# A change to a kernel

A Trainium2 kernel in raw Bass. Each change is traced through the code before it is run; then its result is given, and at the end why.

## The inputs

From the reference program:

~~~python
kernel_name = 'mk_xattn_ffn_d1_seqx_r2_db2d44'
~~~

The reference program's inputs, by name, type and shape:

~~~text
x: float32 [32, 512, 512]
ctx_1024: float32 [32, 512, 512]
L0_xattn_Wq: float32 [512, 512]
L0_xattn_bq: float32 [512]
L0_xattn_Wk: float32 [512, 512]
L0_xattn_bk: float32 [512]
L0_xattn_Wv: float32 [512, 512]
L0_xattn_bv: float32 [512]
L0_ffn_gate_weight: float32 [8, 512]
L0_ffn_ln_gamma: float32 [512]
L0_ffn_ln_beta: float32 [512]
L0_ffn_wi: float32 [8, 512, 2048]
L0_ffn_wo: float32 [8, 2048, 512]
L0_ffn_conf_w1: float32 [256, 512]
L0_ffn_conf_b1: float32 [256]
L0_ffn_conf_w2: float32 [1, 256]
L0_ffn_conf_b2: float32 [1]
L0_ffn_comp_w: float32 [1, 512]
L0_ffn_comp_b: float32 [1]
~~~

## The kernel

This version passes the check below. Parts that the changes do not touch are left out, as marked.

~~~python
import concourse.bass as bass
import numpy as np
from concourse import mybir
from contextlib import ExitStack
P = 128
BATCH, SEQ, DIM = 32, 512, 512
ROWT = SEQ // P
CB = DIM // P
EXPERTS, INNER = 8, 2048
CAPACITY = 2 * (4 * 1024) // EXPERTS
SLOTS = EXPERTS * CAPACITY
META = 8
# ... lines 13 to 18 left out
STEPS = HALF // P
# ... lines 20 to 75 left out
class Chain:
    def __init__(self, engine, sem, per):
        self.engine, self.sem, self.per = engine, sem, per
    def begin(self, round_, done=0):
        self.base, self.n = round_ * self.per, done
    def step(self, ins):
        self.n += 1
        ins.then_inc(self.sem, 1)
        return self.n
    def wait(self, n=None):
        self.engine.wait_ge(self.sem, self.base + (self.n if n is None else n))
    def end(self):
        assert self.n == self.per, (self.n, self.per)
def wait(engine, sem, value):
    if not isinstance(value, int) or value > 0:
        engine.wait_ge(sem, value)
def xattn_moe_kernel(nc, x, ctx_in, ctx_back, wq, wk, wv, bq, bk, bv, gate, gamma, beta, wi, wo, out):
# ... lines 93 to 111 left out
    with outer:
        def sem(name):
            return outer.enter_context(nc.semaphore(name))
        eye = outer.enter_context(nc.sbuf_tensor("eye", [P, P], f32))
# ... lines 116 to 118 left out
        with ExitStack() as mem:
# ... lines 120 to 127 left out
            inv = sb("inv", [P, 2, 2, 256])
# ... lines 129 to 144 left out
                          inv_dim=1.0 / DIM, minus_inv_dim=-1.0 / DIM, centre=MAP_CENTRE, slope=-0.1 * R_MAP, level=1.0 - 0.1 * 0.5 + 0.1 * MAP_TOP)
            const = {n: sb(n, [P, ROWT]) for n in values}
            bias16 = sb("bias16", [16, 3, 4, 8])
            running = sb("running", [P, EXPERTS])
            x_in, c_in = (w[:].rearrange("p a (b n) -> p (a b) n", n=DIM) for w in w_raw)
            c_back = sb("c_back", [P, DIM])
            c_tick = sb("c_tick", [1, 1])
            x_res = sb("x_res", [P, ROWT, DIM])
            q_rows = x_in
# ... lines 154 to 159 stand in the diff
            s1, s2 = ([sb(f"{n}_{i}", [P, 2, 4, P]) for i in (0, 1)] for n in ("s1", "s2"))
            tri32, ones32 = s2[0][:, 0, 0], s2[0][:, 0, 1]
            prod = sb("prod", [P, 4, 2, DIM])
            kv_raw = prod[:].rearrange("p (w a) b n -> p w (a b) n", w=2)
            r_spec = sb("r_spec", [P, 2, 2, 4, P])
            q_raw = r_spec[:].rearrange("p a s c e -> p (a s) (c e)")
            real_row = sb("real_row", [65, 2, DIM])
            real_in = sb("real_in", [16, 3, 2, 4, 8])
            real_t = sb("real_t", [16, 2, 4, 4, 8])
# ... lines 169 to 188 left out
            pair = [pb(f"pair{i}", [P, 2, 512]) for i in (0, 1)]
            xt_ps = [pb(f"xt_ps{i}", [P, 512]) for i in (0, 1)]
            even_ps, odd_ps = pb("even_ps", [P, 512]), pb("odd_ps", [P, 512])
# ... lines 192 to 217 left out
            inv_mm, unfold = sem("inv_mm"), sem("unfold")
# ... lines 219 to 221 left out
            logit_ev, logit_ready = sem("logit_ev"), sem("logit_ready")
            route, exp_done, rank_mm = sem("route"), sem("exp_done"), sem("rank_mm")
            real_step = sem("real_step")
            SUMS, STAT1, STAT2, CONV, HAM, UNF, ROUTE, REAL = 8, 15, 12, 12, 30, 8, 13, 15
# ... lines 226 to 233 left out
            def on(b):
                return not isinstance(b, int) or 0 <= b < BATCH
            def seq(v, b):
                return v[bass.ds(b, 1), :, :].rearrange("a (t p) n -> p (a t) n", p=P)
            with nc.Block() as block:
                @block.sync
                def _(sp):
                    early = set()
                    def first_call(f, b):
                        known = isinstance(b, int) and (f, b) in early
                        if isinstance(b, int):
                            early.add((f, b))
                        return not known
                    def load_x(b):
                        if not on(b) or isinstance(b, int) and b < 2:
# ... lines 249 to 258 left out
                    def load_c(b):
                        if not on(b) or isinstance(b, int) and b < 2:
# ... lines 261 to 263 left out
                    def real_out(b):
# ... lines 265 to 268 left out
                        if last_sequence(b):
                            sp.wait_ge(qf_ready, BATCH * FOLD)
                            sp.wait_ge(cf_ready, BATCH * FOLDS_C)
                            for k in range(2):
                                load_weights(sp, w_raw, raw_in, wi, wo, 0, k)
                    def real_spread(b):
# ... lines 275 to 279 left out
                        if isinstance(b, int) and b == 0:
# ... lines 281 to 289 left out
                    def real_store(b):
# ... lines 291 to 297 left out
                        if isinstance(b, int) and b == 0:
                            clear(2)
                            clear(3)
                    def load_res(b):
                        if not first_call(load_res, b):
                            return
                        if not on(b) or isinstance(b, int) and b < 1:
                            return
                        if last_sequence(b):
                            sp.wait_ge(f1_mm, b * 8 + 4)
                            sp.dma_start(residual(b), seq(x, b)).then_inc(last_res_loaded, 16)
                        else:
                            sp.wait_ge(base_stored, b * 16)
                            sp.dma_start(residual(b), seq(x, b)).then_inc(res_loaded, 16)
                    def store(b):
                        if not on(b):
                            return
                        if isinstance(b, int) and b == BATCH - 2:
# ... lines 316 to 319 left out
                        sp.dma_start(seq(out, b), residual(b)).then_inc(base_stored, 16)
# ... lines 321 to 330 left out
                    for dst, src in ((signs[:].rearrange("p a b c -> p (a b c)"), c_sgn),
# ... lines 332 to 336 left out
                                     (inv[:].rearrange("p a b c -> p (a b c)"), c_inv),
# ... lines 338 to 344 left out
                    sp.dma_start(residual(0), seq(x, 0)).then_inc(res_loaded, 16)
# ... lines 346 to 364 left out
                    for b in range(30, BATCH + 5):
                        body(b)
                    sp.wait_ge(base_stored, 16 * BATCH)
                    for sent in scattered:
                        sp.wait_ge(sent, 32 * BATCH)
                @block.tensor
                def _(pe):
                    def dft(b, w, u):
                        if not on(b):
                            return
                        if isinstance(b, int) and b == 0 and w == 0 and u == 0:
# ... lines 376 to 384 left out
                        ps = xt_ps[u % 2]
                        even = ps[:, 0:256].rearrange("p (s h j) -> p h s j", s=2, h=2)
# ... lines 387 to 390 left out
                        for t in range(2):
                            if w == 0:
                                last = nc.tensor.matmul(ps[:, 256 + t * P:256 + (t + 1) * P], folded[:, 1, t, u * P:(u + 1) * P],
# ... lines 394 to 396 left out
                            last = nc.tensor.matmul(ps[:, 256:512], folded[:, 1, t, u * P:(u + 1) * P], fwd_o[:, t],
                                                    start=False, stop=True,
                                            skip_group_check=True)
                        last.then_inc(f1_mm, 1)
                    def remove_high(b, w, u):
                        if not on(b):
                            return
                        if isinstance(b, int) and b == 0 and w == 0 and u == 0:
# ... lines 405 to 408 left out
                    def project(b, k, s):
# ... lines 410 to 412 left out
                        first = isinstance(b, int) and b == 0
# ... lines 414 to 423 left out
                        for c in range(CB):
                            if k == 0 and s == 0:
                                pe.wait_ge(f1_low, b * 8 + 4 + c + 1)
                            for n, (spec, w) in enumerate(terms):
                                last = nc.tensor.matmul(pair[k % 2][:, s, :],
# ... lines 429 to 431 left out
                        if s == 1:
                            last.then_inc(f2_mm, 1)
                    def gate_sums():
                        pe.wait_ge(setup_v, 11)
                        for c in range(CB):
                            nc.tensor.matmul(even_ps[:, 0:EXPERTS], ones32, gate_b[:, c, :], start=(c == 0), stop=(c == CB - 1))
                        for c in range(CB):
                            last = nc.tensor.matmul(odd_ps[:, 0:EXPERTS], ones32, gate_g[:, c, :], start=(c == 0), stop=(c == CB - 1))
                        last.then_inc(setup_mm, 1)
                    def inverse(b, t, tile):
                        if not on(b):
                            return
                        if t == 0 and tile == 0:
                            if isinstance(b, int) and b == 0:
                                pe.wait_ge(setup_v, SETUP)
                            pe.wait_ge(ham, b * HAM + HAM_E)
                            pe.wait_ge(real_stored, b * 16 + 16)
                            if on(b - 1):
# ... lines 450 to 462 stand in the diff
                    def turn(b, p, t):
                        if not on(b):
                            return
                        pe.wait_ge(unfold, b * UNF + TILE_DONE[t])
                        if t < 2 and on(b + 2):
                            pe.wait_ge(f1_low, (b + 2) * 8 + 7 + t)
                        else:
                            pe.wait_ge(g_ev, b * 4 + t - 1)
                        for c in range(CB):
                            last = nc.tensor.transpose(xt_ps[t % 2][:, c * P:(c + 1) * P],
                                                       rows[p][:, t, c * P:(c + 1) * P], eye[:])
                        last.then_inc(g_mm, 1)
                    def logits(b, h):
                        if not on(b):
                            return
                        pe.wait_ge(g_ev, b * 4 + 2 * h + 2)
                        if h == 0:
                            pe.wait_ge(unfold, b * UNF + UNF)
                        for c in range(CB):
                            last = nc.tensor.matmul(even_ps[32 * c:32 * c + 32, h * 256:h * 256 + 256], gate_w[:, c, :],
                                                    x_tok_t[:, :, c, :], start=True, stop=True, tile_position=(0, 32 * c))
                        last.then_inc(logit_mm, 1)
                    def logits_turn(b):
# ... lines 486 to 491 stand in the diff
                                                    start=True, stop=True)
                        last.then_inc(logit_ready, 1)
                    def ranks(b):
# ... lines 495 to 502 stand in the diff
                                         start=True, stop=True, skip_group_check=True)
                        for t in range(ROWT + 1):
                            o = odd_ps[:, t * EXPERTS:(t + 1) * EXPERTS]
                            for u in range(t):
                                last = nc.tensor.matmul(o, ones[:], onehot[:, u, :], start=False, stop=True,
                                                        skip_group_check=True)
                            if t < ROWT:
                                nc.tensor.matmul(o, tri[:], onehot[:, t, :], start=False, stop=True,
                                                 skip_group_check=True)
                        last.then_inc(rank_mm, 1)
                    def body(b, p):
# ... lines 514 to 533 left out
                        turn(b - 3, 1 - p, 0)
                        project(b - 1, 0, 1)
                        turn(b - 3, 1 - p, 1)
# ... lines 537 to 540 left out
                        turn(b - 3, 1 - p, 2)
                        turn(b - 3, 1 - p, 3)
                        logits(b - 3, 0)
                        project(b - 1, 3, 0)
                        logits(b - 3, 1)
# ... lines 546 to 549 left out
                        project(b - 1, 4, 1)
                        project(b - 1, 5, 0)
                        project(b - 1, 5, 1)
                        dft(b, 0, 1)
                    for b in range(6):
                        body(b, b % 2)
                    with pe.Fori(6, 30, 2) as b:
                        body(b, 0)
                        body(b + 1, 1)
# ... lines 559 to 573 stand in the diff
                @block.scalar
                def _(act):
                    def high_query():
                        nc.scalar.activation(w_qh[:], q_raw, ACT.Copy).then_inc(scaled, 1)
                    def high_weights():
                        for n, high in enumerate((w_kh, w_vh)):
                            nc.scalar.activation(high[:], kv_raw[:, n], ACT.Copy, scale=memory_scale()).then_inc(scaled, 1)
                    def row_sum(b, n, t, src, into, ready, read, sums, unused):
                        if n == 0:
# ... lines 583 to 604 left out
                    def sums_x2(b, p):
                        if not on(b):
                            return
                        for n in range(ROWT):
                            t = (0, 2, 1, 3)[n] if last_sequence(b) else n
                            if last_sequence(b):
                                act.wait_ge(unfold, b * UNF + TILE_DONE[t])
                            row_sum(b, n, t, rows[p], sum2, (unfold, b * UNF + TILE_DONE[t] if last_sequence(b) else b * UNF + UNF),
# ... lines 613 to 640 left out
                    def spectrum_high(b, w, u):
                        if not on(b):
                            return
                        if isinstance(b, int) and b == 0 and u == 0:
# ... lines 645 to 653 left out
                    def spectrum_low(b, w, u):
# ... lines 655 to 658 left out
                        if isinstance(b, int) and b == 0 and w == 1 and u == 3:
                            high_weights()
                    def real_part(b, k):
# ... lines 662 to 665 left out
                        xz = pair[k % 2][:].rearrange("p s (h l e) -> p s h l e", h=2, l=2)[:, :, :, 1]
                        nc.scalar.activation(turned[k % 2][:, 0], xz[:, 1], ACT.Copy, scale=-1.0).then_inc(re_ready, 1)
                        nc.scalar.activation(turned[k % 2][:, 1], xz[:, 0], ACT.Copy).then_inc(re_ready, 1)
                    def real_bin(b, k):
# ... lines 670 to 674 left out
                        nc.scalar.activation(real_row[32 * k:32 * k + 1], pair[k % 2][0:1, :, :], ACT.Copy).then_inc(real_ev, 1)
                    def base_of(b, p):
# ... lines 677 to 679 left out
                        for t in range(ROWT):
                            nc.scalar.activation(residual(b)[:, t, :], rows[p][:, t, 0:DIM], ACT.Identity,
# ... lines 682 to 693 left out
                    def logits_out(b):
# ... lines 695 to 697 left out
                        nc.scalar.activation(parts, even_ps[:], ACT.Copy).then_inc(logit_ev, 1)
                    def exps(b):
                        if not on(b):
                            return
                        act.wait_ge(route, b * ROUTE + 4)
# ... lines 703 to 751 left out
                    for b in range(30, BATCH + 2):
                        body(b, b % 2)
                    end = BATCH - 1
                    sums_x2(end, 1)
                    squares_x2(end, 1, 0, ROWT)
                    logits_out(end)
                    base_of(end, 1)
                    exps(end)
                @block.gpsimd
                def _(pool):
# ... lines 762 to 776 left out
                    def stats1(b):
# ... lines 778 to 785 left out
                        c.step(tv(a, var, k["eps"], ALU.add)); c.wait()
# ... lines 787 to 791 left out
                    def start1(b):
# ... lines 793 to 798 left out
                        c.step(tv(e, map_e[:], k["one"], ALU.add)); c.wait()
                        c.step(tv(map_s[:], e, k["minus_one"], ALU.pow))
                    def scales1(b):
# ... lines 802 to 808 left out
                        c.step(tv(v, v, k["level"], ALU.add)); c.wait()
# ... lines 810 to 812 left out
                        c.end()
                    def stats2(b, p):
# ... lines 815 to 824 left out
                        c.step(tv(a, var, k["eps"], ALU.add)); c.wait()
# ... lines 826 to 828 left out
                        c.step(tv(v2, v2, k["eps"], ALU.add)); c.wait()
                        c.step(tv(n2, v2, k["minus_half"], ALU.pow)); c.wait()
                        c.step(tv(a2, rstd, n2, ALU.mult))
                        c.step(tv(s1_, rstd, k["one"], ALU.add)); c.wait()
                        c.step(tv(nb, neg, rstd, ALU.mult))
                        c.step(tv(nb2, neg, a2, ALU.mult))
                        c.end()
                    def real_bins(b):
                        if not on(b):
                            return
                        if isinstance(b, int) and b == 0:
                            pool.wait_ge(consts_in, 16 * SETUP_DMAS)
                            ts(bias16[:], bias16[:], float(SEQ), 0.0, ALU.mult, ALU.add).then_inc(zeroed, 1)
                            pool.wait_ge(zeroed, ZEROED)
                        wait(pool, unfold, (b - 1) * UNF + 1)
# ... lines 844 to 847 left out
                        c.step(tv(real_in[:, :, 0], real_in[:, :, 0], bias16[:], ALU.add)); c.wait()
                        left = real_in[:, 0]
                        for which, to in ((1, real_u), (2, real_p)):
# ... lines 851 to 863 left out
                            c.step(tv(pairs[:, :, 0:4:2], pairs[:, :, 0:4:2], pairs[:, :, 1:4:2], ALU.add)); c.wait()
                            c.step(tv(to[:].rearrange("q s k e -> q s (k e)"), pairs[:, :, 0], pairs[:, :, 2], ALU.add))
# ... lines 866 to 868 left out
                        c.end()
                    def add_rows(b):
# ... lines 871 to 875 left out
                        nc.gpsimd.dma_start(c_in[:, 0:2], seq(ctx_in, b)[:, 2:4], accum_op=ALU.add).then_inc(c_summed, 16)
                    def scatter(b, p):
                        if not on(b):
                            return
                        if isinstance(b, int) and b == 0:
                            pool.wait_ge(slots_clear, 64)
                        pool.wait_ge(route, b * ROUTE + ROUTE)
                        pool.wait_ge(base_ready, b * 4 + 4)
                        tv(token[:], token[:], k["seq"], ALU.add).then_inc(token_next, 1)
# ... lines 885 to 909 left out
                    for b in range(30, BATCH + 5):
                        body(b, b % 2)
                @block.vector
                def _(dve):
                    v = nc.vector
                    setup = Chain(dve, setup_v, SETUP)
                    hc, uc, ro = Chain(dve, ham, HAM), Chain(dve, unfold, UNF), Chain(dve, route, ROUTE)
                    def fold_again(b, src, dst, ready):
                        dve.wait_ge(ready, b * FOLD + 2)
                        v.tensor_tensor(dst[:, 0, 0], src[:, 0], src[:, 1], ALU.add).then_inc(ready, 1)
                        v.tensor_tensor(dst[:, 0, 1], src[:, 0], src[:, 1], ALU.subtract).then_inc(ready, 1)
                    def folds_q(b, part):
                        if on(b):
                            if part == 0:
                                dve.wait_ge(q_ready, b * 4 + 4)
                                wait(dve, f1_mm, b * 8)
                                v.tensor_tensor(q_fold[:, 1], q_rows[:, 0:2], q_rows[:, 2:4], ALU.subtract).then_inc(qf_ready, 1)
                            elif part == 1:
                                v.tensor_tensor(q_rows[:, 0:2], q_rows[:, 0:2], q_rows[:, 2:4], ALU.add).then_inc(qf_ready, 1)
                            else:
                                fold_again(b, q_rows, q_fold, qf_ready)
                        if isinstance(b, int) and b == 0 and part == 2:
                            gate_parts()
                            low_weights()
                    def folds_c(b):
                        if on(b):
                            if isinstance(b, int) and b == 0:
# ... lines 937 to 939 left out
                            v.scalar_tensor_tensor(c_in[:, 2], c_in[:, 2], -2.0, c_in[:, 0], ALU.mult, ALU.add).then_inc(cf_ready, 1)
                            v.tensor_tensor(c_in[:, 3], c_in[:, 3], c_back[:], ALU.subtract).then_inc(cf_ready, 1)
                            wait(dve, f1_mm, b * 8 - 4)
                            v.tensor_tensor(c_fold[:, 0, 0], c_in[:, 0], c_in[:, 1], ALU.add).then_inc(cf_ready, 1)
                            v.tensor_tensor(c_fold[:, 0, 1], c_in[:, 0], c_in[:, 1], ALU.subtract).then_inc(cf_ready, 1)
                            dve.wait_ge(cf_ready, b * FOLDS_C + 2)
                            v.scalar_tensor_tensor(c_fold[:, 1, 0], c_in[:, 3], paired[:, 0:1], c_in[:, 2], ALU.mult, ALU.add).then_inc(cf_ready, 1)
                            v.scalar_tensor_tensor(c_fold[:, 1, 1], c_in[:, 2], paired[:, 1:2], c_in[:, 3], ALU.mult, ALU.add).then_inc(cf_ready, 1)
                    def low_weights():
                        dve.wait_ge(scaled, 1)
                        v.tensor_tensor(w_ql[:], q_raw, w_qh[:].bitcast(f32), ALU.subtract).then_inc(w_split, 1)
                        for n, (high, low) in enumerate(((w_kh, w_kl), (w_vh, w_vl))):
                            dve.wait_ge(scaled, n + 2)
                            v.scalar_tensor_tensor(low[:], kv_raw[:, n], memory_scale(), high[:].bitcast(f32),
                                                   ALU.mult, ALU.subtract).then_inc(w_split, 1)
                        dve.wait_ge(w_split, 3)
                    def gate_parts():
# ... lines 957 to 959 left out
                        setup.step(v.tensor_scalar(empty[:, 0, DIM:DIM + 1].bitcast(i32), token[:, 0:1], 0.0,
                                                   float(BATCH * SEQ), ALU.mult, ALU.add))
# ... lines 962 to 966 left out
                    def gate_means():
                        dve.wait_ge(setup_mm, 1)
                        setup.step(v.tensor_copy(gate_c[:], even_ps[:, 0:EXPERTS]))
                        setup.step(v.tensor_scalar(gate_m[:], odd_ps[:, 0:EXPERTS], 1.0 / DIM, None, ALU.mult))
                        setup.wait()
                        setup.step(v.tensor_tensor(gate_g, gate_g, bass.AP(gate_m[:].tensor, gate_m[:].offset, [list(gate_m[:].ap[0]), [0, CB], [1, EXPERTS]]), ALU.subtract))
                        setup.end()
                        setup.wait()
                    def convert(b, k):
                        if not on(b):
                            return
                        if isinstance(b, int) and b == 0 and k == 1:
# ... lines 979 to 990 left out
                        wy = pair[k % 2][:].rearrange("p s (h l e) -> p s h l e", h=2, l=2)[:, :, :, 0]
                        i_xz = turned[k % 2][:]
                        last = dst[:, 0, 3:4, :]
                        d_c = bass.AP(last.tensor, last.offset, [list(last.ap[0]), [4 * P, 2], [-P, 2], [1, P]])
                        v.tensor_tensor(dst[:, :, 0:2, :], wy, i_xz, ALU.add).then_inc(conv, 1)
                        v.tensor_tensor(d_c, wy, i_xz, ALU.subtract).then_inc(conv, 1)
# ... lines 997 to 1022 left out
                    def sums(b, k, part):
# ... lines 1024 to 1027 left out
                        if part == 0:
                            hc.wait(n0 + 1)
                            hc.step(v.tensor_tensor(prod[:, 0], prod[:, 0], prod[:, 1], ALU.subtract))
                        elif part == 1:
                            hc.wait(n0 + 2)
                            hc.step(v.tensor_tensor(prod[:, 2], prod[:, 2], prod[:, 3], ALU.add))
                        elif part == 2:
                            hc.wait()
                            hc.step(v.tensor_tensor(l[:, :, 1:3, :], blocks(1, 3), blocks(3, 3), ALU.add))
                        else:
                            hc.step(v.tensor_tensor(l[:, :, 0:4:3, :], blocks(0, 7), blocks(2, 3), ALU.subtract))
                    def back_to_parts(b, tile):
                        if not on(b):
                            return
                        wait(dve, inv_mm, b * 4 - 1 + tile)
# ... lines 1043 to 1048 left out
                        hc.step(v.tensor_tensor(r[:, :, :, 0], s[:, :, 0:2, :], both, ALU.add))
                        hc.step(v.tensor_tensor(r[:, 0, :, 1], s[:, 1, 0:2, :], d_c[1], ALU.subtract))
                        hc.step(v.tensor_tensor(r[:, 1, :, 1], d_c[0], s[:, 0, 0:2, :], ALU.subtract))
                        if tile == 1:
                            hc.end()
                    def add_even(b, p, t):
                        if not on(b):
                            return
                        uc.begin(b, t * 4)
                        if t == 0:
                            if last_sequence(b):
                                dve.wait_ge(last_res_loaded, 16)
                            else:
                                dve.wait_ge(res_loaded, b * 16 + 16)
                            wait(dve, scattered[p], (b - p) * 32)
                            wait(dve, base_ready, (b - 1) * 4)
# ... lines 1065 to 1082 stand in the diff
                        if not on(b):
                            return
                        ro.begin(b, part)
                        if part == 0:
                            dve.wait_ge(logit_ready, b + 1)
                            dve.wait_ge(stat2, b * STAT2 + STAT2)
                            wait(dve, rank_mm, b)
                            wait(dve, route, b * ROUTE)
                            lg = odd_ps[:, LOGITS:LOGITS + ROWT * EXPERTS].rearrange("p (t e) -> p t e", t=ROWT)
                            a2 = rows[p][:, :, DIM + 2:DIM + 3]
                            ro.step(v.tensor_tensor(logit[:], lg, a2.broadcast_to([P, ROWT, EXPERTS]), ALU.mult))
                            return
                        ro.wait()
                        if part == 1:
                            ro.step(v.tensor_tensor(logit[:], logit[:], bass.AP(gate_c[:].tensor, gate_c[:].offset, [list(gate_c[:].ap[0]), [0, ROWT], [1, EXPERTS]]), ALU.add))
                        elif part == 2:
                            ro.step(v.tensor_reduce(top[:], logit[:], AX.X, ALU.max))
                        elif part == 3:
                            ro.step(v.tensor_tensor(over[:], logit[:], top[:].unsqueeze(2).broadcast_to([P, ROWT, EXPERTS]), ALU.subtract))
                        elif part == 4:
                            ro.step(v.scalar_tensor_tensor(cand[:], over[:], 0.0, iota8[:], ALU.is_ge, ALU.mult))
                        elif part == 5:
                            ro.step(v.tensor_reduce(first[:], cand[:], AX.X, ALU.min))
                        else:
                            ro.step(v.tensor_tensor(onehot[:], iota8[:], first[:].unsqueeze(2).broadcast_to([P, ROWT, EXPERTS]), ALU.is_equal))
                    def last_block(t):
                        end = BATCH - 1
                        dve.wait_ge(g_mm, end * 4 + t + 1)
                        if t < 2:
                            dve.wait_ge(logit_ready, end)
                        else:
                            dve.wait_ge(logit_mm, end * 2 + 1)
                        v.tensor_copy(x_tok_t[:, t % 2].rearrange("p c e -> p (c e)"), xt_ps[t % 2][:]).then_inc(g_ev, 1)
                    def place(b, p, part):
# ... lines 1117 to 1119 left out
                        if part == 0:
# ... lines 1121 to 1125 left out
                            ro.step(v.tensor_copy(running[:], odd_ps[:, ROWT * EXPERTS:(ROWT + 1) * EXPERTS]))
                        elif part == 1:
                            rk = odd_ps[:, 0:ROWT * EXPERTS].rearrange("p (t e) -> p t e", t=ROWT)
                            ro.step(v.tensor_tensor(picked[:], rk, onehot[:], ALU.mult))
                        elif part == 2:
                            ro.wait()
                            ro.step(v.tensor_reduce(rank[:], picked[:], AX.X, ALU.add))
                        else:
                            ro.wait()
                            ro.step(v.scalar_tensor_tensor(slot_i[p][:], rank[:], float(EXPERTS), first[:], ALU.mult, ALU.add))
                            ro.end()
                    def body(b, p):
# ... lines 1138 to 1141 left out
                        choose(b - 4, p, 0)
                        sums(b - 2, 1, 0)
                        choose(b - 4, p, 1)
                        sums(b - 2, 1, 1)
                        choose(b - 4, p, 2)
                        sums(b - 2, 1, 2)
                        choose(b - 4, p, 3)
                        sums(b - 2, 1, 3)
                        choose(b - 4, p, 4)
                        folds_q(b - 1, 0)
                        choose(b - 4, p, 5)
                        folds_q(b - 1, 1)
                        choose(b - 4, p, 6)
# ... lines 1155 to 1173 left out
                        products(b - 2, 4, 1)
                        convert(b - 1, 0)
                        sums(b - 2, 4, 0)
                        sums(b - 2, 4, 1)
                        sums(b - 2, 4, 2)
                        sums(b - 2, 4, 3)
                        folds_c(b)
                        convert(b - 1, 1)
                        products(b - 2, 5, 0)
# ... lines 1183 to 1190 stand in the diff
                    for b in range(7):
                        body(b, b % 2)
                    with dve.Fori(7, 29, 2) as b:
                        body(b, 1)
                        body(b + 1, 0)
                    for b in range(29, BATCH + 2):
# ... lines 1197 to 1213 stand in the diff
                        place(end, 1, part)
        experts(nc, outer, slots, eye, gam, bet, w_raw, raw_in, wi, wo, out)
def load_weights(sp, w_raw, raw_in, wi, wo, e, k):
    raw = w_raw[k % 2]
    for h in range(2):
        at = h * HALF + k * P
        sp.dma_start(raw[:, 0, h * 512:(h + 1) * 512].rearrange("p (c n) -> p c n", c=CB),
                     wi[bass.ds(e, 1), :, at:at + P].rearrange("a (c p) n -> p (a c) n", p=P)).then_inc(raw_in[k % 2], 16)
    sp.dma_start(raw[:, 1].rearrange("p (h n) -> p h n", h=2),
                 wo[bass.ds(e, 1)].rearrange("a (h k p) n -> k p (a h) n", h=2, p=P)[k]).then_inc(raw_in[k % 2], 16)
def experts(nc, outer, slots, eye, gam, bet, w_raw, raw_in, wi, wo, out):
# ... lines 1225 to 1228 left out
    with ExitStack() as mem:
# ... lines 1230 to 1272 left out
        def on(q):
            return not isinstance(q, int) or 0 <= q < LAST
        def group_on(n):
            return not isinstance(n, int) or 0 <= n < EXPERTS * 2
        with nc.Block() as block:
            @block.sync
            def _(sp):
# ... lines 1280 to 1288 left out
                def weights(q, e, k):
                    if isinstance(q, int) and q < 2:
# ... lines 1291 to 1309 left out
            def _(pool):
# ... lines 1311 to 1313 left out
                def store(e, g):
# ... lines 1315 to 1317 left out
                    nc.gpsimd.tensor_tensor(tally[:], tally[:], unit[:], ALU.add).then_inc(tallied, 1)
                    for t in range(GT):
                        nc.gpsimd.indirect_dma_start(
                            out.rearrange("b s n -> (b s) n"),
                            bass.IndirectOffsetOnAxis(ap=meta[g][:, t, 0:1].bitcast(u32), axis=0),
                            res[:, t, :], None, bounds_check=BATCH * SEQ - 1, oob_is_err=False).then_inc(mixed_stored, 16)
# ... lines 1324 to 1330 left out
            def _(pe):
# ... lines 1332 to 1336 left out
                def turn(n, c, q):
                    if not group_on(n):
                        return
                    first = isinstance(n, int) and n == 0
                    if not first:
                        pe.wait_ge(normed_ready, n * GT + GT)
                    if not first:
                        wait(pe, tok_ready, n * CB + c)
                        pe.wait_ge(fifth_ready, q + 1)
                    bank = out_ps[c] if first else v_bank
                    for t in range(GT):
                        if first and c == 0:
                            pe.wait_ge(normed_ready, t + 1)
                        last = nc.tensor.transpose(bank[:, t * P:(t + 1) * P], normed[:, t, c * P:(c + 1) * P], eye[:])
                    last.then_inc(tr_mm, 1)
                def product(dst, q, i, a, b, start=False):
                    g, w = i // STEPS, i % 2
                    for k in range(2):
                        for x, y in ((wi_h, tok_h), (wi_l, tok_h), (wi_h, tok_l)):
                            last = nc.tensor.matmul(dst, x[w][:, a, k, :], y[g][:, b, k, :],
                                                    start=start and k == 0 and x is wi_h and y is tok_h, stop=False,
                                                    skip_group_check=True)
                    return last
                def first_products(q, n, i):
                    if not on(q):
                        return
                    opening = isinstance(q, int) and q == 0
# ... lines 1364 to 1377 left out
                def sixth_product(q, i):
                    if not on(q):
                        return
                    if isinstance(q, int) and q == 0:
# ... lines 1382 to 1394 left out
                def down(q, n, i, t):
# ... lines 1396 to 1405 left out
                    for h, block in enumerate(((C11, C21), (C12, C22))[t // 2]):
# ... lines 1407 to 1410 left out
                        last = nc.tensor.matmul(out_ps[t][:], ah, ol, start=False, stop=(j == STEPS - 1 and h == 1))
                    last.then_inc(out_mm, 1)
                def step(e, i):
                    q = e * 16 + i
                    j, n = i % STEPS, e * 2 + i // STEPS
                    before, early = (i - 1) % 16, (i - 2) % 16
                    n_early = e * 2 + (i - 2) // STEPS
                    first_products(q, n, i)
                    if q - 1 >= CLOSED:
                        last_product(q - 1, before)
                    down(q - 2, n_early, early, 0)
                    if on(q) and 1 <= j <= CB:
                        turn(n + 1, j - 1, q)
                    sixth_product(q, i)
                    second_product(q, i)
                    down(q - 2, n_early, early, 1)
                    late_products(q, i)
                    if q < CLOSED:
                        last_product(q, i)
                    down(q - 2, n_early, early, 2)
                    down(q - 2, n_early, early, 3)
                mark_banks()
                for c in range(CB):
                    turn(0, c, 0)
# ... lines 1435 to 1440 left out
            def _(act):
                def norm(n, g):
                    if not group_on(n):
                        return
                    first = isinstance(n, int) and n == 0
# ... lines 1446 to 1455 left out
                def affine(n, c):
# ... lines 1457 to 1461 left out
                    bank = out_ps[c] if isinstance(n, int) and n == 0 else v_bank
                    nc.scalar.activation(tok32[:, c, :], bank[:], ACT.Identity, bias=bet[:, c:c + 1],
                                         scale=gam[:, c:c + 1]).then_inc(tok_ready, 1)
                def tokens_high(n, g, part):
                    if not group_on(n):
                        return
                    if part == 0:
                        act.wait_ge(tok_ready, n * CB + (4 if isinstance(n, int) and n == 0 else 2))
                        wait(act, p4_mm, (n - 1) * STEPS)
                        nc.scalar.activation(tok_h[g][:, B21:B22 + 1], halves(tok32[:, 0:2, :]), ACT.Copy).then_inc(tok_high, 1)
                    elif part == 1:
# ... lines 1473 to 1557 left out
                def residual(n, g, tiles):
                    if not group_on(n):
                        return
                    wait(act, mixed_stored, n * 64)
                    for t in tiles:
                        nc.scalar.activation(res[:, t, :], got[g][:, t, 0:DIM], ACT.Identity,
                                             bias=got[g][:, t, DIM + 5:DIM + 6],
                                             scale=got[g][:, t, DIM + 4:DIM + 5]).then_inc(res_ready, 1)
                def step(e, i):
                    q = e * 16 + i
                    j, g, n = i % STEPS, i // STEPS, e * 2 + i // STEPS
                    before, after = (i - 1) % 16, (i + 1) % 16
                    seed_x(q, i)
                    keep_fifth(q, i)
                    inner_high(q - 1, before, 0)
                    gelu_21(q - 1)
                    inner_high(q - 1, before, 1)
                    if q > 0:
                        weights_high(q + 1, after)
                    seed_w(q, i)
                    gelu_11(q)
                    weight_sums_high(q + 1, after)
                    down_weights_high(q + 1, after)
                    gelu_22(q)
                    gelu_12(q)
                    if not on(q):
                        return
                    if j == 0:
                        norm(n + 1, 1 - g)
                    if 1 <= j <= CB:
                        affine(n + 1, j - 1)
                    if j == 3:
                        tokens_high(n + 1, 1 - g, 0)
                    if j == 4:
                        residual(n, g, (0, 1, 2))
                    if j == 5:
                        tokens_high(n + 1, 1 - g, 1)
                        tokens_high(n + 1, 1 - g, 2)
                        residual(n, g, (3,))
                    if j == 6:
                        tokens_high(n + 1, 1 - g, 3)
# ... lines 1599 to 1614 left out
            def _(dve):
# ... lines 1616 to 1618 left out
                def affine_first(c):
                    dve.wait_ge(tr_mm, c + 1)
                    v.tensor_scalar(tok32[:, c, :], out_ps[c][:], gam[:, c:c + 1], bet[:, c:c + 1],
                                    ALU.mult, ALU.add).then_inc(tok_ready, 1)
                def tokens_add(n):
# ... lines 1624 to 1629 left out
                    v.tensor_tensor(t1, b12, b11, ALU.subtract).then_inc(tok_added, 1)
                    v.tensor_tensor(t3, b22, b12, ALU.subtract).then_inc(tok_added, 1)
                    dve.wait_ge(tok_added, n * 4 + 1)
                    v.tensor_tensor(t2, b22, t1, ALU.subtract).then_inc(tok_added, 1)
                    dve.wait_ge(tok_added, n * 4 + 3)
                    v.tensor_tensor(t4, b21, t2, ALU.subtract).then_inc(tok_added, 1)
                def tokens_low(n, g, part):
# ... lines 1637 to 1641 left out
                    elif part == 1:
# ... lines 1643 to 1647 left out
                    v.tensor_tensor(low, src, high.bitcast(f32), ALU.subtract).then_inc(tok_low, 1)
                def weights_add(q, i, part):
# ... lines 1650 to 1654 left out
                    if part == 0:
# ... lines 1656 to 1660 left out
                        v.tensor_tensor(s1, a21, a22, ALU.add).then_inc(w_added, 1)
                        v.tensor_tensor(s3, a11, a21, ALU.subtract).then_inc(w_added, 1)
                    else:
                        dve.wait_ge(w_added, q * 4 + 1)
                        v.tensor_tensor(s2, s1, a11, ALU.subtract).then_inc(w_added, 1)
                        dve.wait_ge(w_added, q * 4 + 3)
                        v.tensor_tensor(s4, a12, s2, ALU.subtract).then_inc(w_added, 1)
                def weights_low(q, i):
# ... lines 1669 to 1671 left out
                    v.tensor_tensor(wi_l[i % 2][:, 0:3].rearrange("p b k n -> p (b k n)"), w_raw[i % 2][:, 0, 0:768],
                                    wi_h[i % 2][:, 0:3].rearrange("p b k n -> p (b k n)").bitcast(f32),
                                    ALU.subtract).then_inc(wi_low, 1)
                def weight_sums_low(q, i):
# ... lines 1676 to 1678 left out
                    v.tensor_tensor(wi_l[i % 2][:, 3:7], w_sum[:], wi_h[i % 2][:, 3:7].bitcast(f32), ALU.subtract).then_inc(wi_low, 1)
                def down_weights_low(q, i):
# ... lines 1681 to 1683 left out
                    v.tensor_tensor(wo_l[i % RING][:].rearrange("p h n -> p (h n)"), w_raw[i % 2][:, 1],
                                    wo_h[i % RING][:].rearrange("p h n -> p (h n)").bitcast(f32), ALU.subtract).then_inc(wo_low, 1)
                def add_22(q, i):
# ... lines 1687 to 1691 left out
                    v.tensor_tensor(pre[:, 0], fifth[i % 2][:], w_ps, ALU.add).then_inc(sum22, 1)
                def add_12(q, i):
# ... lines 1694 to 1697 left out
                    v.tensor_tensor(pre[:, 1], fifth[i % 2][:], y_ps, ALU.add).then_inc(sum12, 1)
                def inner_low(q, i, part):
# ... lines 1700 to 1704 left out
                    v.tensor_tensor(act_l[i % INNER_RING][:, two], act32[:, two], act_h[i % INNER_RING][:, two].bitcast(f32),
                                    ALU.subtract).then_inc(done, 1)
                def mix(n, g, tiles):
                    if not group_on(n):
                        return
                    for t in tiles:
# ... lines 1711 to 1713 left out
                        v.scalar_tensor_tensor(res[:, t, :], out_ps[t][:], meta[g][:, t, 1:2], res[:, t, :],
                                               ALU.mult, ALU.add).then_inc(mixed_ready, 1)
                def step(e, i):
                    q = e * 16 + i
                    j, g, n = i % STEPS, i // STEPS, e * 2 + i // STEPS
                    before, after = (i - 1) % 16, (i + 1) % 16
                    if q > 0:
                        weights_add(q + 1, after, 0)
                        weights_add(q + 1, after, 1)
                    inner_low(q - 1, before, 0)
                    if j == 2:
                        mix(n - 1, 1 - g, (2, 3))
                    if on(q):
                        if j == 4:
                            tokens_low(n + 1, 1 - g, 0)
                        if j == 5:
                            tokens_add(n + 1)
                        if j == 6:
                            tokens_low(n + 1, 1 - g, 1)
                            tokens_low(n + 1, 1 - g, 2)
                        if j == 7:
                            tokens_low(n + 1, 1 - g, 3)
                    inner_low(q - 1, before, 1)
                    if j == 1:
                        mix(n - 1, 1 - g, (0,))
                    if q > 0:
                        weights_low(q + 1, after)
                    weight_sums_low(q + 1, after)
                    add_22(q, i)
                    add_12(q, i)
                    down_weights_low(q + 1, after)
                    if j == 1:
                        mix(n - 1, 1 - g, (1,))
# ... lines 1747 to 1766 left out
def kernel(**inputs):
# ... lines 1768 to 1773 left out
    inputs["ctx_back"] = np.asarray(inputs["ctx_1024"])[:, rows_back].reshape(BATCH, 2, P, DIM)
# ... lines 1775 to 1784 left out
    out = nc.dram_tensor("out", (BATCH, SEQ, DIM), mybir.dt.float32, kind="ExternalOutput").ap()
# ... lines 1786 to 1788 left out
~~~

## The check

Each version is built for the chip and then run in the instruction-level simulator with its race detector on. The run must end, and the outputs must be finite and agree with the reference within bounds. A version can fail by a data race, a semaphore race, a deadlock, NaN or inf, wrong values, a read of memory that it has not written, or a refusal by the build. The simulator fills memory that was never written with NaN and refuses most reads of bytes that still belong to an earlier tile.

## Change 1, to the kernel above

~~~diff
--- before.py
+++ after.py
@@ -154,6 +154,10 @@
             q_fold, c_fold = (sb(n, [P, 2, 2, DIM]) for n in ("q_fold", "c_fold"))
             def last_sequence(b):
                 return isinstance(b, int) and b == BATCH - 1
+            def banks(b, t):
+                if last_sequence(b):
+                    return pair[0][:, t], pair[1][:, t]
+                return even_ps[:], odd_ps[:]
             def residual(b):
                 return c_fold[:].rearrange("p a t n -> p (a t) n") if last_sequence(b) else x_res[:]
             turned = [sb(f"turned{i}", [P, 2, 2, P]) for i in (0, 1)]
@@ -450,13 +454,13 @@
                                 pe.wait_ge(logit_ev, b)
                         elif t == 0:
                             pe.wait_ge(ham, b * HAM + HAM_O)
-                            if on(b - 1):
-                                pe.wait_ge(route, (b - 1) * ROUTE + (1 if last_sequence(b) else 11))
-                        else:
+                            if on(b - 1) and not last_sequence(b):
+                                pe.wait_ge(route, (b - 1) * ROUTE + 11)
+                        elif not last_sequence(b):
                             pe.wait_ge(unfold, b * UNF + (2 if tile == 0 else 4))
-                        ps = (even_ps, odd_ps)[tile]
+                        ps = banks(b, t)[tile]
                         for s in range(2):
-                            last = nc.tensor.matmul(ps[:], inv[:, tile, s, t * P:(t + 1) * P],
+                            last = nc.tensor.matmul(ps, inv[:, tile, s, t * P:(t + 1) * P],
                                                     r_spec[:, tile, s].rearrange("p c e -> p (c e)"),
                                                     start=(s == 0), stop=(s == 1))
                         last.then_inc(inv_mm, 1)
@@ -486,6 +490,8 @@
                         if not on(b):
                             return
                         pe.wait_ge(logit_ev, b + 1)
+                        if last_sequence(b):
+                            pe.wait_ge(route, (b - 1) * ROUTE + 11)
                         for t in range(ROWT):
                             o = LOGITS + t * EXPERTS
                             last = nc.tensor.matmul(odd_ps[:, o:o + EXPERTS], parts[:, t * P:(t + 1) * P], chosen[:],
@@ -495,8 +501,6 @@
                         if not on(b):
                             return
                         pe.wait_ge(route, b * ROUTE + 7)
-                        if isinstance(b, int) and b == BATCH - 2:
-                            pe.wait_ge(unfold, BATCH * UNF)
                         so_far = running[:]
                         nc.tensor.matmul(odd_ps[:, 0:(ROWT + 1) * EXPERTS], eye[:],
                                          bass.AP(so_far.tensor, so_far.offset, [list(so_far.ap[0]), [0, ROWT + 1], [1, EXPERTS]]),
@@ -559,15 +563,13 @@
                     for b in range(30, BATCH + 2):
                         body(b, b % 2)
                     end = BATCH - 1
-                    for t in range(2):
-                        for tile in range(2):
+                    for tile in range(2):
+                        for t in range(2):
                             inverse(end, t, tile)
-                    turn(end, 1, 0)
-                    turn(end, 1, 1)
+                    for t in range(ROWT):
+                        turn(end, 1, t)
+                    logits(end, 0)
                     ranks(end - 1)
-                    turn(end, 1, 2)
-                    turn(end, 1, 3)
-                    logits(end, 0)
                     logits(end, 1)
                     logits_turn(end)
                     ranks(end)
@@ -1065,18 +1067,18 @@
                             if p:
                                 dve.wait_ge(slots_clear, 64)
                         lo, hi = rows[p][:, t, 0:DIM], rows[p][:, t + 2, 0:DIM]
-                        dve.wait_ge(inv_mm, b * 4 + 2 * t + 1)
-                        uc.step(v.tensor_tensor(lo, residual(b)[:, t, :], even_ps[:], ALU.add))
-                        uc.step(v.tensor_tensor(hi, residual(b)[:, t + 2, :], even_ps[:], ALU.add))
+                        dve.wait_ge(inv_mm, b * 4 + (t if last_sequence(b) else 2 * t) + 1)
+                        uc.step(v.tensor_tensor(lo, residual(b)[:, t, :], banks(b, t)[0], ALU.add))
+                        uc.step(v.tensor_tensor(hi, residual(b)[:, t + 2, :], banks(b, t)[0], ALU.add))
                     def add_odd(b, p, t):
                         if not on(b):
                             return
                         uc.begin(b, t * 4 + 2)
                         lo, hi = rows[p][:, t, 0:DIM], rows[p][:, t + 2, 0:DIM]
-                        dve.wait_ge(inv_mm, b * 4 + 2 * t + 2)
+                        dve.wait_ge(inv_mm, b * 4 + (t + 3 if last_sequence(b) else 2 * t + 2))
                         uc.wait()
-                        uc.step(v.tensor_tensor(lo, lo, odd_ps[:], ALU.add))
-                        uc.step(v.tensor_tensor(hi, hi, odd_ps[:], ALU.subtract))
+                        uc.step(v.tensor_tensor(lo, lo, banks(b, t)[1], ALU.add))
+                        uc.step(v.tensor_tensor(hi, hi, banks(b, t)[1], ALU.subtract))
                         if t == 1:
                             uc.end()
                     def choose(b, p, part):
@@ -1183,8 +1185,6 @@
                         products(b - 2, 5, 1)
                         convert(b - 1, 2)
                         sums(b - 2, 5, 0)
-                        if isinstance(b, int) and b == BATCH + 1:
-                            choose(b - 3, 1 - p, 0)
                         sums(b - 2, 5, 1)
                         sums(b - 2, 5, 2)
                         sums(b - 2, 5, 3)
@@ -1197,17 +1197,17 @@
                         body(b, b % 2)
                     end = BATCH - 1
                     back_to_parts(end, 1)
-                    for part in range(1, 7):
-                        choose(end - 1, 0, part)
                     for t in range(2):
                         add_even(end, 1, t)
                         add_odd(end, 1, t)
                     last_block(0)
                     last_block(1)
+                    for part in range(7):
+                        choose(end - 1, 0, part)
+                    last_block(2)
+                    last_block(3)
                     for part in range(4):
                         place(end - 1, 0, part)
-                    last_block(2)
-                    last_block(3)
                     for part in range(7):
                         choose(end, 1, part)
                     for part in range(4):
~~~

### Trace

1. The hunks, in order.
 - `banks(b, t)` is new: it gives `pair[0][:, t], pair[1][:, t]` for b=31, else `even_ps[:], odd_ps[:]`.
 - `inverse`: for b=31 the `route` and `unfold` waits go; the output bank is `banks(b, t)[tile]`.
 - `logits_turn`: for b=31 a wait `route >= 30*13+11` is added.
 - `ranks`: at b=30 the wait `unfold >= 32*8` goes.
 - PE tail: the inverses run tile-major; four turns, then `logits(end, 0)`, then `ranks(end - 1)`.
 - `add_even`/`add_odd`: the `inv_mm` thresholds and PSUM operands change for b=31.
 - DVE body: `choose(30)` part 0 leaves body 33.
 - DVE tail: `last_block(0)`, `last_block(1)`, all of `choose(30)`, `last_block(2)`, `last_block(3)`, `place(30)`.

2. Legality of `banks`. `pair[i]` is [P, 2, 512] fp32, so `pair[i][:, t]` is one 2 KiB bank of 512 columns, the shape of `even_ps[:]`. The matmul writes 512 columns into one bank with start on s=0. Each `tensor_tensor` reads one PSUM operand beside one SBUF operand, which VectorE permits. A loop register makes `last_sequence` false and so takes the old branch. `pair` is resolved when the closure is called, after its definition. Legal.

3. `inv_mm` for b=31. It stands at 124 after sequence 30. The new PE order gives even t0 = 125, even t1 = 126, odd t0 = 127, odd t1 = 128. `add_even` waits 124+t+1 = 125, 126; `add_odd` waits 124+t+3 = 127, 128. Each count names the matmul that wrote the bank read. `back_to_parts(31, tile)` waits 123 and 124, counts from sequence 30, whose order is unchanged.

4. Are the `pair` banks free when `inverse(31)` writes them? Their last writers are `project(31, 4, ·)` and `project(31, 5, ·)`, earlier on the same queue. Their readers are `convert` on DVE and `real_part`, `real_bin` on ACT. The first inverse waits `ham >= 31*HAM + HAM_E` and `real_stored >= 31*16+16`. The Hadamard sums consume the products of converted data, and `convert` consumes `turned`, written by `real_part`. `real_bin` feeds the real path ending in `real_stored`. The odd tile writes `pair[1]` only after `HAM_O`. `HAM_E` itself is left out; HAM=30 fits four k values of two products and four sums plus two groups of three in `back_to_parts`. The waits inside `products` are left out too.

5. Do PE writes meet DVE reads in one bank? Four inverses take four different banks, so even t1 into `pair[0][:, 1]` while DVE reads `pair[0][:, 0]` is another bank. The Trainium skill's PSUM page allows different banks at the same time. The removed `unfold` waits protected reuse of the two old banks, and no bank is reused here.

6. Old data in `even_ps`. `logits(31, 0)` overwrites it. The first inverse still waits `logit_ev >= 31`, so ACT has read sequence 30's logits; `logits` also waits `unfold >= 32*8`. Closed for the former use of `even_ps`.

7. Old data in `odd_ps`. `choose(30)` part 0 now reads its LOGITS columns late. The tail's writers are `ranks(30)`, `logits_turn(31)` and `ranks(31)`. `ranks(30)` waits `route >= 397`, after part 6. `logits_turn(31)` waits `route >= 401`. With ROUTE=13 and `place` parts 3, 2, 1 as steps 13, 12, 11, step 11 is `picked`, the last `odd_ps` read; the `running` copy precedes it. Removing `unfold >= 256` from `ranks(30)` is sound because `add_odd(31)` no longer reads `odd_ps`.

8. Is there a wait cycle between the PE and DVE tails? DVE: `back_to_parts(31, 1)`, adds, `last_block(0)` (g_mm 125), `last_block(1)` (126), `choose(30)`, `last_block(2)` (g_mm 127, logit_mm 63). PE: inverses, turn 0 (g_ev 123), turn 1 (124), turn 2 (125, from `last_block(0)`), turn 3 (126, from `last_block(1)`), `logits(31, 0)` (g_ev 126), giving logit_mm 63. Nothing there needs `choose(30)`. Then `ranks(30)` needs `choose(30)`, already issued ahead of `last_block(2)`. `logits(31, 1)` needs g_ev 128, both last blocks. `place(30)` follows them and needs `ranks(30)`, earlier on PE. `logits_turn(31)` needs `place(30)` part 1 and `logit_ev` 32, both reachable. No cycle.

9. Data slots for the last blocks. `last_block(0)` overwrites `x_tok_t[:, 0]` after `logit_ready >= 31`, hence after `logits(30, 1)`. `last_block(2)` overwrites it after logit_mm 63. Turn 2 rewrites `xt_ps[0]` after `last_block(0)` raised g_ev to 125. Each reuse is ordered.

10. Could another engine block now that `choose(30)` comes later? `exps(30)` on ACT waits `route >= 394`, which now sits behind the inverses and adds of 31. Those adds need `base_ready >= 120` (sequence 29), `scattered[1] >= 960` (through 29) and `last_res_loaded`; the inverses need `logit_ev` 31 and `real_stored`. ACT's `sums_x2(31)` comes after its bodies and nothing before `choose(30)` waits on it. `choose(30)` needs `stat2` of 30, as it did. The ACT and SP body order is partly left out; the tail shows `logits_out`, `base_of`, `exps` in that order, so for 30 the items needed come ahead of `exps`. One cycle would be SP holding `real_store(31)` behind a store that waits on `exps(30)`; no printed line shows that.

11. Shared route buffers. `choose(31)` part 0 waits `rank_mm >= 31` and `route >= 403`, so `onehot`, `logit` and `first` of 30 are consumed before they are overwritten. `ranks(31)` reads `running` after `route >= 410`. The chain's counts still run in order, 391 to 403.

12. Weighing. No certain fault appears. The riskiest access is `inverse(31)` writing `pair`, closed by the `ham ... HAM_E`/`HAM_O` and `real_stored` waits; the next is the later `choose(30)`, whose waits close without a cycle. The remaining doubt is in left-out body order. The forecast is a pass.

Verdict before the run: it passes the check (chance of passing: 84 in 100).

### Result

The version passed the check.

## Why change 1 passed

A near version failed with a data race:

~~~text
PsumBankConflict: PSUM bank conflict (core 0): PE WRITE(odd_ps) and the earlier DVE READ(odd_ps) both use PSUM bank 7, partitions 0-31, and nothing orders them: the earlier instruction is DVE instruction #2342 and engine PE is only synchronized with DVE instructions through #2338.
Prior Instruction I-8545 : DVE TensorTensor out=[dt.float32@picked_set:[[32, 128], [1, 32]]] in=[dt.float32@odd_ps_set:[[512, 128], [1, 32]], dt.bfloat16@onehot_set:[[32, 128], [1, 32]]] op=AluOpType.mult  update:S[route]++1
[cut]
~~~

From that version to this one:

~~~diff
--- before.py
+++ after.py
@@ -491,4 +491,6 @@
                             return
                         pe.wait_ge(logit_ev, b + 1)
+                        if last_sequence(b):
+                            pe.wait_ge(route, (b - 1) * ROUTE + 11)
                         for t in range(ROWT):
                             o = LOGITS + t * EXPERTS
~~~

The place most easily broken is the bank of `odd_ps` between sequences 30 and 31. On DVE, `place(end - 1, 0, part)` stands after `last_block(3)`, and its part 1 reads `odd_ps` into `picked`. On PE, `logits(end, 1)` waits for `g_ev` 4*31+4 = 128, which `last_block(3)` raises. That covers nothing in `place`. `logits_turn(end)` then writes `odd_ps` at `LOGITS`. Its `logit_ev` wait names ACT's copy of `even_ps`, not the DVE read.

The added `pe.wait_ge(route, (b - 1) * ROUTE + 11)` asks for 30*13+11 = 401. With `ROUTE` 13 and `place` ending in `picked`, `rank`, `slot_i`, step 11 is the multiply into `picked`, the last `odd_ps` read of sequence 30.

The near version lacks only this wait. Its message names a DVE multiply reading `odd_ps` with `onehot` into `picked`, updating `route`, against a PE write to bank 7. The cut message does not name the PE instruction; `logits_turn(31)` is likely. PE was ordered through DVE #2338, and the read is #2342. That gap fits `last_block(3)` followed by steps 8, 9, 10 and 11.

The deciding rule is from the message and the PSUM page: a PE write and a DVE read of one bank and quadrant must be ordered, even at different columns.

The trace in hindsight. The forecast was right. Step 7 decided it: "`logits_turn(31)` waits `route >= 401`", with `picked` as "the last `odd_ps` read"; the near run confirms that this wait carries the order. Step 12 ranks the `pair` writes ahead of this place, yet step 7 had closed it.



Step 4 rested on the unprinted `HAM_E` and on the waits left out of `products`. Step 10 inferred the ACT order for sequence 30 from the tail and left the SP order open. The pass settles both doubts for the simulator only. No chip run is shown.

To carry over. When DVE reads of a PSUM bank are moved behind the semaphore update that used to order a later PE write, check that some wait of PE covers the last of those reads, even where the columns differ.
